# A change to a kernel

A Trainium2 kernel in Tile. Each change is traced through the code before it is run; then its result is given, and at the end why.

## The inputs

The reference program's inputs, by name, type and shape:

~~~text
L0_attn_x: float32 [1, 2048, 512]
L0_attn_w_qkv: float32 [1536, 512]
L0_attn_b_qkv: float32 [1536]
L0_attn_w_out: float32 [512, 512]
L0_attn_b_out: float32 [512]
L0_ffn_gate_W_packed: int32 [4096, 256]
L0_ffn_gate_scales: float32 [4096, 16]
L0_ffn_up_W_packed: int32 [4096, 256]
L0_ffn_up_scales: float32 [4096, 16]
L0_ffn_down_W_packed: int32 [512, 2048]
L0_ffn_down_scales: float32 [512, 128]
~~~

## The kernel

This version passes the check below. Parts that the changes do not touch are left out, as marked.

~~~python
import math
from contextlib import ExitStack
import concourse.bass as bass
import concourse.tile as tile
from concourse import mybir
from concourse.masks import make_identity
from concourse._compat import with_exitstack
F32 = mybir.dt.float32
F16 = mybir.dt.float16
BF16 = mybir.dt.bfloat16
U32 = mybir.dt.uint32
I32 = mybir.dt.int32
AF = mybir.ActivationFunctionType
ALU = mybir.AluOpType
AX = mybir.AxisListType
P = 128
S = 2048
D = 512
H = 16
HD = 32
NT = S // P
NB = S // 512
NG = 8
NPAIR = H // 2
NQ = H // 4
EPS = 1e-5
STARTS = (0, 4, 12, 24)
MASKED = -1e30
@with_exitstack
def macaron_kernel(ctx: ExitStack, tc: tile.TileContext, x, packed, scales, wqk, bqk, wv, bv, wo, bo, out):
    nc = tc.nc
    PSUM = bass.MemoryType.PSUM
    const = ctx.enter_context(tc.tile_pool(name="const", bufs=1))
    res = ctx.enter_context(tc.tile_pool(name="res", bufs=1))
    small = ctx.enter_context(tc.tile_pool(name="small", bufs=2))
    store = ctx.enter_context(tc.tile_pool(name="store", bufs=1, space=bass.MemoryType.DRAM))
    ps_one = ctx.enter_context(tc.tile_pool(name="ps_one", bufs=7, space=PSUM))
    ps_acc = ctx.enter_context(tc.tile_pool(name="ps_acc", bufs=1, space=PSUM))
    xpair = [res.tile([P, 2, D], F32, tag=f"x{t}", name=f"x{t}") for t in range(NT // 2)]
    xs = [xpair[t // 2][:, t % 2, :] for t in range(NT)]
    def load_x(tb):
        for t in range(4 * tb, 4 * tb + 4):
            nc.sync.dma_start(out=xs[t], in_=x[t * P : (t + 1) * P, :])
    load_x(0)
    ident = const.tile([P, P], F32, tag="ident", name="ident")
    make_identity(nc, ident)
    eps = const.tile([P, 1], F32, tag="eps", name="eps")
    nc.gpsimd.memset(eps, EPS)
    ones_b = const.tile([P, P], BF16, tag="ones_b", name="ones_b")
    nc.gpsimd.memset(ones_b, 1.0)
    identb = const.tile([P, P], BF16, tag="identb", name="identb")
    make_identity(nc, identb)
    mask_f = const.tile([P, P], F32, tag="mask_f", name="mask_f")
    nc.gpsimd.memset(mask_f, 0.0)
    nc.gpsimd.affine_select(
        out=mask_f, in_=mask_f, compare_op=ALU.is_ge, fill=MASKED, base=0, pattern=[[-1, P]], channel_multiplier=1
    )
    mask_b = const.tile([P, P], BF16, tag="mask_b", name="mask_b")
    nc.gpsimd.tensor_copy(mask_b, mask_f)
    def norm_steps(phase, tb, t_out, temp, on_act=False):
        nm = f"{phase}_{tb}"
        mv = small.tile([P, 4, 2], F32, tag="mv", name=f"mv_{nm}")
        rstd = small.tile([P, 4], F32, tag="rstd", name=f"rstd_{nm}")
        nbias = small.tile([P, 4], F32, tag="nbias", name=f"nbias_{nm}")
        def moments(i):
            st = small.tile([P, 6], F32, tag="st", name=f"st_{nm}_{i}")
            nc.vector.bn_stats(out=st, in_=xs[4 * tb + i])
            nc.vector.bn_aggr(out=mv[:, i, :], in_=st)
        def stats(i):
            moments(i)
            moments(i + 1)
            if i == 2:
                nc.scalar.activation(rstd, mv[:, :, 1], AF.Sqrt, bias=eps)
                nc.vector.reciprocal(rstd, rstd)
                if on_act:
                    nc.vector.scalar_tensor_tensor(nbias, mv[:, :, 0], -1.0, rstd, ALU.mult, ALU.mult)
        xn = [None] * 4
        def normalize(i):
            xn[i] = temp(f"xn_{nm}_{i}")
            if on_act:
                nc.scalar.activation(xn[i], xs[4 * tb + i], AF.Identity, bias=nbias[:, i : i + 1], scale=rstd[:, i : i + 1])
            else:
                nc.vector.tensor_scalar(
                    xn[i], xs[4 * tb + i], mv[:, i, 0:1], rstd[:, i : i + 1], ALU.subtract, ALU.mult
                )
        def transpose(i):
            xnv = xn[i].rearrange("t (jc p b) -> t jc b p", jc=2, b=2)
            pt = ps_one.tile([P, 4, P], F32, tag="one", name=f"pt_{nm}_{i}")
            for k in range(4):
                nc.tensor.transpose(pt[:, k, :], xnv[:, k // 2, k % 2, :], ident)
            nc.scalar.copy(t_out[:, :, i * P : (i + 1) * P], pt)
        steps = [lambda i=i: stats(i) for i in (0, 2)]
        for i in range(5):
            if i < 4:
                steps.append(lambda i=i: normalize(i))
            if i > 0:
                steps.append(lambda i=i: transpose(i - 1))
        return steps
    def x_transposed(phase, tb):
        return res.tile([P, 4, 512], F32, tag=f"xT{tb}", name=f"xT_{phase}_{tb}")
    kept = {}
    def ffn(phase, finish, behind, ready=()):
        with tc.tile_pool(name=f"w{phase}", bufs=1) as wp, tc.tile_pool(name=f"dq{phase}", bufs=1) as dq, tc.tile_pool(
            name=f"act{phase}", bufs=1
        ) as ap:
            def load_codes(m, g, h):
                nm = f"{phase}_{m}_{g}_{h}"
                pk = dq.tile([P, 512], I32, tag="pk", name=f"pk_{nm}", bufs=2)
                sc = dq.tile([P, 512], F32, tag="sc", name=f"sc_{nm}", bufs=2)
                if m < 2:
                    cols = slice(256 * h, 256 * h + 256)
                    nc.sync.dma_start(out=pk.rearrange("p (c n) -> p c n", c=2), in_=packed[m][g][:, :, cols])
                    for c in range(2):
                        nc.sync.dma_start(
                            out=sc[:, bass.ts(c, 256)],
                            in_=scales[m][g, c][:, cols].unsqueeze(1).to_broadcast([8, 16, 256]),
                        )
                else:
                    nc.sync.dma_start(out=pk, in_=packed[m][g][:, h, :])
                    nc.sync.dma_start(out=sc, in_=scales[m][g, h].unsqueeze(1).to_broadcast([8, 16, 512]))
                return pk, sc
            def dequant_steps(m, g, h, pk, sc, dest):
                nm = f"{phase}_{m}_{g}_{h}"
                w = pk.bitcast(U32)
                mag = dq.tile([P, 512], U32, tag="mag", name=f"mag_{nm}")
                val = dq.tile([P, 512, 2], F16, tag="val", name=f"val_{nm}")
                f16 = mag.bitcast(F16)
                v16 = val.rearrange("p n b -> p (n b)")
                v32 = v16.bitcast(U32)
                tsc, stt = nc.vector.tensor_scalar, nc.vector.scalar_tensor_tensor
                def scaled(b):
                    o, v, s = dest(b), val[:, :, b], sc
                    if m < 2:
                        v, s = [t.rearrange("p (i n) -> p i n", i=4) for t in (v, s)]
                    else:
                        v, s = [t.rearrange("p (h n) -> p h n", h=2) for t in (v, s)]
                    stt(o, v, 0.25, s, ALU.mult, ALU.mult)
                return [
                    lambda: tsc(mag, w, 9, 0x0E00, ALU.logical_shift_left, ALU.bitwise_and),
                    lambda: stt(mag, w, 21, mag, ALU.logical_shift_left, ALU.bitwise_or),
# ... lines 141 to 143 left out
                    lambda: tsc(v16, f16, 2.0, -4.0, ALU.mult, ALU.add),
                    lambda: nc.vector.tensor_tensor(v16, f16, v16, ALU.min),
                    lambda: stt(v32, w, 0x80008000, v32, ALU.bitwise_and, ALU.bitwise_or),
                    lambda: scaled(0),
                    lambda: scaled(1),
                ]
            def keep(key, w):
                kept[key] = store.tile(list(w.shape), F32, tag=f"kept_{key}", name=f"kept_{key}")
                nc.sync.dma_start(out=kept[key], in_=w)
            class Rows:
                def __init__(self, g, h):
                    self.w = wp.tile([P, 2, 7, 2, P], F32, tag="w", name=f"w_{phase}_{g}_{h}", bufs=2)
                    self.g, self.h = g, h
                    self.codes = [None, None]
                    if phase == 2:
                        nc.sync.dma_start(out=self.w, in_=kept[g, h])
                def load(self, m):
                    self.codes[m] = load_codes(m, self.g, self.h)
                def steps(self, m):
                    w = self.w[:, m]
                    a11, a21, a12, a22, s3, s2, s4 = [w[:, i] for i in range(7)]
                    eng = nc.gpsimd
                    return dequant_steps(
                        m, self.g, self.h, *self.codes[m],
                        lambda b: w[:, :4, b, :],
                    ) + [
                        lambda: eng.tensor_tensor(s3, a11, a21, ALU.subtract),
                        lambda: eng.tensor_tensor(a21, a21, a22, ALU.add),
                        lambda: eng.tensor_tensor(s2, a21, a11, ALU.subtract),
                        lambda: eng.tensor_tensor(s4, a12, s2, ALU.subtract),
                    ]
                def keep(self):
                    keep((self.g, self.h), self.w)
                def factors(self, m):
                    a11, s1, a12, a22, s3, s2, s4 = [self.w[:, m, i] for i in range(7)]
                    return [None, a11, a12, s4, a22, s1, s2, s3]
            xT, xsum = {}, {}
            def token_sums(tp, eng):
                b1, b2 = xT[2 * tp], xT[2 * tp + 1]
                t = xsum[tp] = wp.tile([P, 3, 2, 512], F32, tag=f"xsum{tp}", name=f"xsum_{phase}_{tp}")
                b11, b21, b12, b22 = b1[:, 0:2, :], b1[:, 2:4, :], b2[:, 0:2, :], b2[:, 2:4, :]
                t3, t2, t4 = [t[:, i] for i in range(3)]
                return [
                    lambda: eng.tensor_tensor(t3, b22, b12, ALU.subtract),
                    lambda: eng.tensor_tensor(b12, b12, b11, ALU.subtract),
                    lambda: eng.tensor_tensor(t2, b22, b12, ALU.subtract),
                    lambda: eng.tensor_tensor(t4, b21, t2, ALU.subtract),
                ]
            def token_factors(tp):
                b1, b2, t = xT[2 * tp], xT[2 * tp + 1], xsum[tp]
                b11, b21, t1, b22 = b1[:, 0:2, :], b1[:, 2:4, :], b2[:, 0:2, :], b2[:, 2:4, :]
                t3, t2, t4 = [t[:, i] for i in range(3)]
                return [None, b11, b21, b22, t4, t1, t2, t3]
            background = []
            def pump(n):
                for _ in range(min(n, len(background))):
                    background.pop(0)()
            def product(ps, a, b):
                for j in range(2):
                    nc.tensor.matmul(ps, lhsT=a[:, j, :], rhs=b[:, j, :], start=(j == 0), stop=(j == 1))
            stt, tt = nc.vector.scalar_tensor_tensor, nc.vector.tensor_tensor
            ORDER = (1, 2, 6, 7, 5, 4, 3)
            def slot(g, rows, tp, sums, fill, rate):
                b = token_factors(tp)
                inter = [
                    ap.tile(
                        [P, 2, 512], F32, tag=f"i{rows.h}_{tb}" if rows.h == 0 else f"i1_{tb % 2}",
                        name=f"inter_{phase}_{g}_{rows.h}_{tb}",
                    )
                    for tb in (2 * tp, 2 * tp + 1)
                ]
                gate = {}
                def gelu(cell, c):
                    nc.scalar.activation(c, c, AF.Gelu_apprx_tanh)
                    gate[cell] = c
                def gated(cell, c):
                    tt(inter[cell % 10 - 1][:, cell // 10 - 1, :], gate[cell], c, ALU.mult)
                for m, done in ((0, gelu), (1, gated)):
                    a = rows.factors(m)
                    nm = f"{phase}_{g}_{rows.h}_{tp}"
                    names = ("pg", "pu")
                    def temp(k, bufs=2):
                        return ap.tile([P, 512], F32, tag=k, name=f"{k}_{m}_{nm}", bufs=bufs)
                    for i in ORDER:
                        ps = ps_one.tile([P, 512], F32, tag="one", name=f"{names[m]}{i}_{nm}")
                        product(ps, a[i], b[i])
                        if i == 1:
                            u2 = temp("u2", 1)
                            nc.scalar.copy(u2, ps)
                        elif i == 2:
                            c11 = temp("c11")
                            tt(c11, ps, u2, ALU.add)
                            done(11, c11)
                        elif i == 6:
                            tt(u2, ps, u2, ALU.add)
                        elif i == 7:
                            u3 = temp("u3")
                            tt(u3, ps, u2, ALU.add)
                        elif i == 5:
                            u4 = temp("u4")
                            nc.scalar.copy(u4, ps)
                            c22 = temp("c22")
                            tt(c22, ps, u3, ALU.add)
                            nc.gpsimd.tensor_tensor(u4, u4, u2, ALU.add)
                            done(22, c22)
                        elif i == 4:
                            tt(u3, ps, u3, ALU.add)
                            done(21, u3)
                        else:
                            tt(u4, ps, u4, ALU.add)
                            done(12, u4)
                        pump(rate)
                        if sums:
                            sums.pop(0)()
                        if fill:
                            fill.pop(0)()
                return inter
            def down_pieces(g, tp, wd, inter):
                (i0a, i0b), (i1a, i1b) = inter
                s = ap.tile([P, 3, 2, 512], F32, tag="s", name=f"s_{phase}_{g}_{tp}")
                s3, s2, s4 = [s[:, i] for i in range(3)]
                eng, parts = (nc.gpsimd, 2) if phase == 1 else (nc.vector, 1)
                sums = []
                for q in range(parts):
                    cols = bass.ts(q, 512 // parts)
                    a11, a21, a12, a22, d3, d2, d4 = [t[:, :, cols] for t in (i0a, i0b, i1a, i1b, s3, s2, s4)]
                    sums += [
                        lambda o=d3, x=a11, y=a21: eng.tensor_tensor(o, x, y, ALU.subtract),
                        lambda o=a21, x=a21, y=a22: eng.tensor_tensor(o, x, y, ALU.add),
                        lambda o=d2, x=a21, y=a11: eng.tensor_tensor(o, x, y, ALU.subtract),
                        lambda o=d4, x=a12, y=d2: eng.tensor_tensor(o, x, y, ALU.subtract),
                    ]
                a = [None, i0a, i1a, s4, i1b, i0b, s2, s3]
                b11, t1, b21, b22, t3, t2, t4 = [wd[:, i] for i in range(7)]
                b = [None, b11, b21, b22, t4, t1, t2, t3]
                u = {}
                def piece(i, q):
                    nm = f"{phase}_{g}_{tp}_{q}"
                    ps = ps_one.tile([P, 2, 256], F32, tag="one", name=f"po{i}_{nm}")
                    for j in range(2):
                        for k in range(2):
                            nc.tensor.matmul(
                                ps[:, j, :], lhsT=a[i][:, k, bass.ts(2 * q + j, P)], rhs=b[i][:, k, :],
                                start=(k == 0), stop=(k == 1),
                            )
                    x1, x2 = xpair[4 * tp + q], xpair[4 * tp + 2 + q]
                    x11, x12, x21, x22 = [x_[:, :, h : h + 256] for x_ in (x1, x2) for h in (0, 256)]
                    def from_bank(dst, other):
                        stt(dst, ps, 0.5, other, ALU.mult, ALU.add)
                    def add(dst, other):
                        nc.gpsimd.tensor_tensor(dst, dst, other, ALU.add)
                    def copied(key, bufs):
                        u[key, q] = ap.tile([P, 2, 256], F32, tag=f"d{key}", name=f"d{key}_{nm}", bufs=bufs)
                        nc.scalar.mul(u[key, q], ps, 0.5)
                    if i == 1:
                        copied(2, 2)
                    elif i == 2:
                        from_bank(x11, x11)
                        add(x11, u[2, q])
                    elif i == 4:
                        from_bank(x21, x21)
                    elif i == 6:
                        from_bank(u[2, q], u[2, q])
                    elif i == 5:
                        copied(4, 1)
                        from_bank(x22, x22)
                        add(u[4, q], u[2, q])
                    elif i == 7:
                        from_bank(u[2, q], u[2, q])
                        add(x21, u[2, q])
                        add(x22, u[2, q])
                    else:
                        from_bank(u[4, q], u[4, q])
                        add(x12, u[4, q])
                        if g == NG - 1:
                            for t0 in (8 * tp + 2 * q, 8 * tp + 4 + 2 * q):
                                for t in (t0, t0 + 1):
                                    finish(t)
                order = [(i, q) for q in range(2) for i in (1, 2, 4)] + [(i, q) for q in range(2) for i in (6, 5, 7, 3)]
                return sums, [lambda i=i, q=q: piece(i, q) for i, q in order]
            def down_steps(wd, g):
                steps = []
                for c in range(2):
                    steps += dequant_steps(2, g, c, *load_codes(2, g, c), lambda b, c=c: wd[:, 2 * c : 2 * c + 2, b, :])
                b11, b12, b21, b22, t3, t2, t4 = [wd[:, i] for i in range(7)]
                eng = nc.gpsimd
                return steps + [
                    lambda: eng.tensor_tensor(t3, b22, b12, ALU.subtract),
                    lambda: eng.tensor_tensor(b12, b12, b11, ALU.subtract),
                    lambda: eng.tensor_tensor(t2, b22, b12, ALU.subtract),
                    lambda: eng.tensor_tensor(t4, b21, t2, ALU.subtract),
                ]
            def run(steps):
                for f in steps:
                    f()
            def normed(nm):
                return ap.tile([P, D], F32, tag="u3", name=nm, bufs=2)
            rows = Rows(0, 0)
            if phase == 1:
                rows.load(0)
                load_x(1)
                rows.load(1)
                load_x(2)
                load_x(3)
            for tb in range(NB):
                xT[tb] = ready[tb] if tb < len(ready) else x_transposed(f"f{phase}", tb)
            norms = [norm_steps(f"f{phase}", tb, xT[tb], normed) if tb >= len(ready) else [] for tb in range(NB)]
            run(norms[0])
            if phase == 1:
                run(rows.steps(0))
            run(norms[1] + token_sums(0, nc.vector))
            if phase == 1:
                run(rows.steps(1))
            background += norms[2] + norms[3] + token_sums(1, nc.gpsimd)
            fill = ([], [])
            for g in range(NG):
                second = Rows(g, 1)
                if phase == 1:
                    for m in range(2):
                        second.load(m)
                    for m in range(2):
                        background += second.steps(m)
                    rows.keep()
                first = [slot(g, rows, 0, *fill, 2 if g > 0 else 4)]
                pump(1 << 30)
                wd = wp.tile([P, 7, 2, 256], F32, tag="wd", name=f"wd_{phase}_{g}")
                if phase == 1:
                    background += down_steps(wd, g)
                    second.keep()
                else:
                    nc.sync.dma_start(out=wd, in_=kept[g])
                first.append(slot(g, rows, 1, [], [], 1))
                last = [slot(g, second, 0, [], [], 1)]
                pump(1 << 30)
                fill = down_pieces(g, 0, wd, [first[0], last[0]])
                if g + 1 < NG:
                    rows = Rows(g + 1, 0)
                    if phase == 1:
                        for m in range(2):
                            rows.load(m)
                            background += rows.steps(m)
                if phase == 1:
                    keep(g, wd)
                last.append(slot(g, second, 1, *fill, 2))
                pump(1 << 30)
                fill = down_pieces(g, 1, wd, [first[1], last[1]])
            run(fill[0])
            steps = behind(normed)
            for i, piece in enumerate(fill[1]):
                piece()
                if i > 1:
                    run(steps[:2])
                    del steps[:2]
            run(steps)
    def attention(xT, xT_f):
        with tc.tile_pool(name="aw", bufs=1) as aw, tc.tile_pool(name="qk", bufs=1) as qkp, tc.tile_pool(
            name="pp", bufs=3
        ) as pp, tc.tile_pool(name="an", bufs=2) as an:
            wqk_sb = aw.tile([P, 2, 4, P], F32, tag="wqk", name="wqk_0")
            nc.sync.dma_start(out=wqk_sb, in_=wqk[0])
            wv_sb = aw.tile([P, 4, D], F32, tag="wv", name="wv_sb")
            bv_sb = aw.tile([P, D], F32, tag="bv", name="bv_sb")
            bqk_sb = aw.tile([P, 2, NQ], F32, tag="bqk", name="bqk_sb")
            bo_sb = aw.tile([P, D], F32, tag="bo", name="bo_sb")
            wo_sb = aw.tile([P, 4, D], F32, tag="wo", name="wo_sb")
            nc.sync.dma_start(out=bqk_sb, in_=bqk)
            nc.sync.dma_start(out=wv_sb, in_=wv)
            nc.sync.dma_start(out=bv_sb, in_=bv.partition_broadcast(P))
            nc.sync.dma_start(out=wo_sb, in_=wo)
            nc.sync.dma_start(out=bo_sb, in_=bo.partition_broadcast(P))
            qT = [qkp.tile([P, S], F32, tag=f"qT{i}", name=f"qT{i}") for i in range(2)]
            kT = [qkp.tile([P, S], F32, tag=f"kT{i}", name=f"kT{i}") for i in range(2)]
            mrow = qkp.tile([P, S], BF16, tag="mrow", name="mrow")
            split = [qkp.tile([P, 4, 64], BF16, tag=f"split{i}", name=f"split{i}") for i in range(2)]
            for t in split:
                nc.gpsimd.memset(t, 0.0)
            dens = [qkp.tile([P, 512], F32, tag=f"den{i}", name=f"den{i}") for i in range(2)]
            for t in dens:
                nc.gpsimd.memset(t, 1.0)
            vaug = qkp.tile([P, NT, NPAIR // 2, 3 * HD], F32, tag="vaug", name="vaug")
            for t in range(NT):
                nc.gpsimd.memset(vaug[:, t, :, HD : 2 * HD], 1.0)
            def normed(nm):
                return an.tile([P, D], F32, tag="both", name=nm)
            norms = []
            for tb in (2, 3):
                xT.append(x_transposed("a", tb))
                norms += norm_steps("a", tb, xT[tb], normed, True)
            def project_qk(u):
                w = wqk_sb
                if u > 0:
                    w = aw.tile([P, 2, 4, P], F32, tag="wqk", name=f"wqk_{u}")
                    nc.sync.dma_start(out=w, in_=wqk[u])
                def piece(tb, j):
                    ps = ps_one.tile([P, 512], F32, tag="one", name=f"pqk_{u}_{j}_{tb}")
                    for k in range(4):
                        nc.tensor.matmul(ps, lhsT=w[:, j, k, :], rhs=xT[tb][:, k, :], start=(k == 0), stop=(k == 3))
                    bias = bqk_sb[:, j, u : u + 1]
                    if j == 0 or u == 0:
                        nc.scalar.activation((qT, kT)[j][u % 2][:, bass.ts(tb, 512)], ps, AF.Identity, bias=bias)
                    else:
                        nc.vector.tensor_scalar(kT[u % 2][:, bass.ts(tb, 512)], ps, bias, None, ALU.add)
                return [lambda tb=tb, j=j: piece(tb, j) for tb in range(NB) for j in range(2)]
            def project_v(half):
                def piece(t2):
                    ps = ps_one.tile([P, 2, 256], F32, tag="one", name=f"pv_{half}_{t2}")
                    for i in range(2):
                        t = 2 * t2 + i
                        for k in range(4):
                            nc.tensor.matmul(
                                ps[:, i, :],
                                lhsT=xT[t // 4][:, k, (t % 4) * P : (t % 4 + 1) * P],
                                rhs=wv_sb[:, k, bass.ts(half, 256)],
                                start=(k == 0),
                                stop=(k == 3),
                            )
                    for i in range(2):
                        nc.vector.tensor_tensor(
                            vaug[:, 2 * t2 + i, :, :].rearrange("p h (b d) -> p h b d", d=HD)[:, :, ::2, :],
                            ps[:, i, :].rearrange("p (h b d) -> p h b d", b=2, d=HD),
                            bv_sb[:, bass.ts(half, 256)].rearrange("p (h b d) -> p h b d", b=2, d=HD),
                            ALU.add,
                        )
                return [lambda t2=t2: piece(t2) for t2 in range(NT // 2)]
            def project_out(u):
                def piece(t):
                    po = ps_one.tile([P, 512], F32, tag="one", name=f"pp_{u}_{t}")
                    nc.tensor.matmul(
                        po, lhsT=attnT[u][:, bass.ts(t, P)], rhs=wo_sb[:, u, :], start=True, stop=True
                    )
                    nc.vector.tensor_tensor(xs[t], po, xs[t], ALU.add)
                return [lambda t=t: piece(t) for t in range(NT)]
            def quadrant(p, a):
                r = 2 * (p % 2) + a
                return slice(HD * r, HD * r + HD)
            later, divisions = [], []
            pending, avs = [], [None]
            def run_later(now):
                while later and later[0][0] <= now:
                    later.pop(0)[1]()
            def maxima(p):
                q, k = qT[(p // 2) % 2], kT[(p // 2) % 2]
                for g in range(NB):
                    parts = an.tile([P, 2, 4, g + 1], F32, tag=f"parts{g}", name=f"parts_{p}_{g}")
                    steps = [(i, kb) for i in range(4) for kb in range(g)] + [(i, g) for i in (3, 2, 1, 0)]
                    for i, kb in steps:
# ... lines 490 to 492 left out
                        def matmuls(a):
                            r = quadrant(p, a)
                            ps[a] = ps_one.tile([P, 512], F32, tag="one", name=f"pm_{p}_{g}_{i}_{kb}_{a}")
                            nc.tensor.matmul(
                                ps[a][:, :n], lhsT=q[r, bass.ts(4 * g + i, P)], rhs=k[r, kb * 512 : kb * 512 + n],
                                start=True, stop=not on_pe,
                            )
                        def mask():
                            if on_pe:
                                for a in range(2):
                                    nc.tensor.matmul(ps[a][:, n - P : n], lhsT=identb, rhs=mask_b, start=False, stop=True)
                        def rest(now):
                            for a in range(2):
                                if kb == g and not on_pe:
                                    own = ps[a][:, n - P : n]
                                    nc.vector.tensor_tensor(own, own, mask_f, ALU.add)
                                nc.vector.tensor_reduce(parts[:, a, i, kb : kb + 1], ps[a][:, :n], AX.X, ALU.max)
                            if i == 0 and kb == g:
                                finish(now)
                        def finish(now):
                            nmax = an.tile([P, 2, 4], F32, tag="nmax", name=f"nmax_{p}_{g}")
# ... lines 514 to 516 left out
                            for j in range(3):
                                piece = sp.rearrange("p i (a c) -> p a i c", c=HD)[:, :, :, j]
                                nc.gpsimd.tensor_copy(piece, left)
                                if j < 2:
                                    nxt = an.tile([P, 2, 4], F32, tag=f"left{j}", name=f"left{j}_{p}_{g}")
                                    nc.gpsimd.tensor_tensor(nxt, left, piece, ALU.subtract)
                                    left = nxt
                            def rows(g=g, sp=sp):
                                h = slice(64 * (p % 2), 64 * (p % 2) + 64)
                                row = ps_one.tile([P, 512], BF16, tag="one", name=f"row_{p}_{g}")
                                for b in range(4):
                                    nc.tensor.transpose(row[h, bass.ts(b, P)], sp[:, b, :], identb)
                                nc.scalar.copy(mrow[h, bass.ts(g, 512)], row[h, :])
# ... lines 530 to 532 left out
            def attend(p):
                q, k, m = qT[(p // 2) % 2], kT[(p // 2) % 2], mrow
                if p % 2 == 0:
                    attnT[p // 2] = an.tile([P, S], F32, tag="attnT", name=f"attnT_{p // 2}", bufs=3)
                dst = attnT[p // 2]
                def values(g, c, off, pt):
                    if c == 0:
                        avs[0] = ps_acc.tile([P, 512], F32, tag="acc", name=f"av_{p}_{g}")
# ... lines 541 to 549 left out
                    if c == 4 * g + 3:
                        both = an.tile([P, 512], F32, tag="both", name=f"both_{p}_{g}")
# ... lines 552 to 556 left out
                        def chunk(j):
                            nc.vector.reciprocal(rc[:, bass.ts(j, P)], rc[:, bass.ts(j, P)])
                            for a in range(2):
                                v = slice(3 * HD * a, 3 * HD * a + HD)
                                nc.gpsimd.tensor_tensor(
                                    dst[quadrant(p, a), bass.ts(4 * g + j, P)],
                                    both[v, bass.ts(j, P)], rc[v, bass.ts(j, P)], ALU.mult,
                                )
                        divisions.extend([None] * 2 + [lambda j=j: chunk(j) for j in range(4)])
                for g in range(NB):
                    for c in range(4 * g + 4):
                        off = max(0, c - 4 * g) * P
                        ps = [None, None]
                        def maxrows(a):
                            r = quadrant(p, a)
                            ps[a] = ps_one.tile([P, 512], F32, tag="one", name=f"ps_{p}_{g}_{c}_{a}")
                            nc.tensor.matmul(
                                ps[a][:, off:],
                                lhsT=ones_b[r.start : r.start + 3, :],
                                rhs=m[r.start : r.start + 3, g * 512 + off : (g + 1) * 512],
                                start=True, stop=False,
                            )
                        def matmuls(a):
                            r = quadrant(p, a)
                            nc.tensor.matmul(
                                ps[a][:, off:],
                                lhsT=k[r, bass.ts(c, P)],
                                rhs=q[r, g * 512 + off : (g + 1) * 512],
                                start=False, stop=True,
                            )
                        def rest():
                            pt = pp.tile([P, 2, 512], F32, tag="pt", name=f"pt_{p}_{g}_{c}")
# ... lines 589 to 609 left out
            def spread(*lists):
                out = [[] for _ in range(NB)]
                for pieces in lists:
                    n = len(pieces) // NB
                    for g in range(NB):
                        out[g] += pieces[n * g : n * g + n]
                return out
            def block_of(n):
                return max(g for g in range(NB) if STARTS[g] <= n)
            def after_step(diagonal, fill, masks):
                nonlocal now
                now += 1
                run_later(now)
                if divisions and not (divisions[0] and diagonal and masks):
                    step = divisions.pop(0)
                    if step:
                        step()
                if diagonal:
                    for _ in range(-(-len(fill[0]) // fill[1])):
                        fill[0].pop(0)()
                    fill[1] -= 1
            qk, v = project_qk(0), project_v(0)
            for piece in qk[:4]:
                piece()
                for step in norms[:3]:
                    step()
                del norms[:3]
            fill = qk[4:6] + v[:2] + qk[6:8] + v[2:]
            for n, (matmuls, mask, rest, diagonal) in enumerate(maxima(0)):
                for a in range(2):
                    matmuls(a)
# ... lines 641 to 643 left out
                run_later(now)
                for step in norms[:2]:
                    step()
                del norms[:2]
                if n >= 4 and (n - STARTS[block_of(n)]) % (block_of(n) + 1) == 0:
                    fill.pop(0)()
            assert not fill
            plan = {
                0: lambda: spread(project_qk(1)),
                2: lambda: spread(project_qk(2)),
                3: lambda: spread(project_out(0)),
                4: lambda: spread(project_v(1)[2:] + [lambda: None] * 2, project_qk(3)),
                5: lambda: spread(project_out(1)),
            }
            for p in range(NPAIR):
                fills = plan[p]() if p in plan else [[] for _ in range(NB)]
                if p == 4:
                    for piece in project_v(1)[:2]:
                        piece()
                extra = {}
                if p + 1 == NPAIR:
                    o2, o3 = project_out(2), project_out(3)
                    fills = [o2[:4], o2[4:8], o2[8:12] + o3[:4], o2[12:] + o3[8:12]]
                    for i in range(4):
                        extra.setdefault(STARTS[3] + 1 + 2 * i, []).append(o3[4 + i])
                    for tb in range(2):
                        xT_f.append(x_transposed("f2", tb))
                        steps = norm_steps(
                            "f2", tb, xT_f[tb], lambda nm: an.tile([P, D], F32, tag="xn", name=nm)
                        )
                        for i, step in enumerate(steps):
                            extra.setdefault(STARTS[3] + (2 + i if tb == 0 else 9 + i // 2), []).append(step)
                ahead = maxima(p + 1) if p + 1 < NPAIR else iter(())
                for n, (maxrows, matmuls, rest, diagonal) in enumerate(attend(p)):
                    if n in STARTS:
                        fill = [fills[STARTS.index(n)], 4]
                    if p == 0 and n < NT:
                        nc.gpsimd.tensor_tensor(xs[n], xs[n], bo_sb, ALU.add)
                    other = next(ahead, None)
                    for a in range(2):
                        maxrows(a)
# ... lines 685 to 691 left out
                    rest()
                    after_step(diagonal, fill, other is not None)
                    for step in extra.get(n, ()):
                        step()
            assert not later
            while pending:
                pending.pop(0)()
            for step in divisions:
                if step:
                    step()
            for piece in o3[12:]:
                piece()
    xT_a = []
    def norms_behind(temp):
        steps = []
        for tb in range(2):
            xT_a.append(x_transposed("a", tb))
            steps += norm_steps("a", tb, xT_a[tb], temp)
        return steps
    ffn(1, lambda t: None, norms_behind)
    xT_f = []
    attention(xT_a, xT_f)
    ffn(2, lambda t: nc.sync.dma_start(out=out[t * P : (t + 1) * P, :], in_=xs[t]), lambda temp: [], xT_f)
def kernel(
    L0_attn_x,
    L0_attn_w_qkv,
    L0_attn_b_qkv,
    L0_attn_w_out,
    L0_attn_b_out,
    L0_ffn_gate_W_packed,
    L0_ffn_gate_scales,
    L0_ffn_up_W_packed,
    L0_ffn_up_scales,
    L0_ffn_down_W_packed,
    L0_ffn_down_scales,
):
    import numpy as np
    import concourse.bacc as bacc
    from concourse.bass_utils import run_bass_kernel_spmd
    def rows(w):
        return np.asarray(w).reshape(NG, 2, P, 2, -1)
    def codes(w):
        return rows(w).reshape(NG, 2, P, 2, 2, P).transpose(0, 5, 4, 1, 3, 2).reshape(NG, P, 2, 512)
    def blocks(s):
        return rows(s).reshape(NG, 2, P, 2, 2, 8).transpose(0, 4, 5, 1, 3, 2).reshape(NG, 2, 8, 512)
    wqkv, bqkv = np.asarray(L0_attn_w_qkv), np.asarray(L0_attn_b_qkv)
    layout = {
        "x": np.asarray(L0_attn_x).reshape(S, D),
        "gate_codes": codes(L0_ffn_gate_W_packed),
        "gate_scales": blocks(L0_ffn_gate_scales),
        "up_codes": codes(L0_ffn_up_W_packed),
        "up_scales": blocks(L0_ffn_up_scales),
        "down_codes": np.asarray(L0_ffn_down_W_packed).T.reshape(NG, 2, P, D).transpose(0, 2, 1, 3),
        "down_scales": np.asarray(L0_ffn_down_scales).T.reshape(NG, 2, 8, D),
        "wqk": wqkv[: 2 * D].reshape(2, NQ, P, 2, P, 2).transpose(1, 4, 0, 3, 5, 2).reshape(NQ, P, 2, 4, P),
        "bqk": bqkv[: 2 * D].reshape(2, NQ, P).transpose(2, 0, 1),
        "wv": wqkv[2 * D :].reshape(D, 2, P, 2).transpose(2, 1, 3, 0).reshape(P, 4, D),
        "bv": bqkv[2 * D :],
        "wo": np.asarray(L0_attn_w_out).T.reshape(4, P, D).transpose(1, 0, 2),
        "bo": np.asarray(L0_attn_b_out),
    }
    nc = bacc.Bacc("TRN2", target_bir_lowering=False, num_devices=1)
    arrays, t = {}, {}
    for name, a in layout.items():
        a = np.ascontiguousarray(a)
        arrays[f"in_{name}"] = a
        t[name] = nc.dram_tensor(f"in_{name}", a.shape, mybir.dt.from_np(a.dtype), kind="ExternalInput").ap()
    out = nc.dram_tensor("out_0", (S, D), F32, kind="ExternalOutput").ap()
    names = ("gate", "up", "down")
    with tile.TileContext(nc) as tc:
        with tc.manual_schedule():
            macaron_kernel(
                tc, t["x"], [t[f"{n}_codes"] for n in names], [t[f"{n}_scales"] for n in names],
                t["wqk"], t["bqk"], t["wv"], t["bv"], t["wo"], t["bo"], out,
            )
    r = run_bass_kernel_spmd(nc, [arrays], core_ids=[0])
    return r.results[0]["out_0"].reshape(1, S, D)
~~~

## The check

Each version is built for the chip and then run in the instruction-level simulator with its race detector on. The run must end, and the outputs must be finite and agree with the reference within bounds. A version can fail by a data race, a semaphore race, a deadlock, NaN or inf, wrong values, a read of memory that it has not written, or a refusal by the build. The simulator fills memory that was never written with NaN and refuses most reads of bytes that still belong to an earlier tile. Tile gives a tile its slot at its first write; tiles of one tag take their slots in the order in which the code first writes them, while other ready work may be reordered; a deadlock over slots is found when the kernel is built.

## Change 1, to the kernel above

~~~diff
--- before.py
+++ after.py
@@ -36,6 +36,9 @@
     store = ctx.enter_context(tc.tile_pool(name="store", bufs=1, space=bass.MemoryType.DRAM))
     ps_one = ctx.enter_context(tc.tile_pool(name="ps_one", bufs=7, space=PSUM))
     ps_acc = ctx.enter_context(tc.tile_pool(name="ps_acc", bufs=1, space=PSUM))
+    wts = ctx.enter_context(tc.tile_pool(name="wts", bufs=2))
+    def weights(nm):
+        return wts.tile([P, 7 * 512], F32, tag="w", name=nm)
     xpair = [res.tile([P, 2, D], F32, tag=f"x{t}", name=f"x{t}") for t in range(NT // 2)]
     xs = [xpair[t // 2][:, t % 2, :] for t in range(NT)]
     def load_x(tb):
@@ -96,10 +99,18 @@
             if i > 0:
                 steps.append(lambda i=i: transpose(i - 1))
         return steps
+    def paced(first, second):
+        a, b = [s[:2] + [s[2], s[3], s[5], s[7]] + [s[4], s[6], s[8], s[9]] for s in (first, second)]
+        (a0, a1, *a), (b0, b1, *b) = a, b
+        an, at, bn, bt = a[:4], a[4:], b[:4], b[4:]
+        return [
+            [a0], [a1], [b0, an[0]], [b1, an[1], at[0]], [an[2], at[1]], [an[3], at[2]],
+            [bn[0], at[3]], [bn[1], bt[0]], [bn[2], bt[1]], [bn[3], bt[2]], [bt[3]],
+        ]
     def x_transposed(phase, tb):
         return res.tile([P, 4, 512], F32, tag=f"xT{tb}", name=f"xT_{phase}_{tb}")
     kept = {}
-    def ffn(phase, finish, behind, ready=()):
+    def ffn(phase, finish, behind, loads, ready=(), first_w=None):
         with tc.tile_pool(name=f"w{phase}", bufs=1) as wp, tc.tile_pool(name=f"dq{phase}", bufs=1) as dq, tc.tile_pool(
             name=f"act{phase}", bufs=1
         ) as ap:
@@ -151,12 +162,13 @@
                 kept[key] = store.tile(list(w.shape), F32, tag=f"kept_{key}", name=f"kept_{key}")
                 nc.sync.dma_start(out=kept[key], in_=w)
             class Rows:
-                def __init__(self, g, h):
-                    self.w = wp.tile([P, 2, 7, 2, P], F32, tag="w", name=f"w_{phase}_{g}_{h}", bufs=2)
+                def __init__(self, g, h, w=None):
+                    self.flat = weights(f"w_{phase}_{g}_{h}") if w is None else w
+                    self.w = self.flat.rearrange("p (m i c n) -> p m i c n", m=2, i=7, c=2)
                     self.g, self.h = g, h
                     self.codes = [None, None]
-                    if phase == 2:
-                        nc.sync.dma_start(out=self.w, in_=kept[g, h])
+                    if phase == 2 and w is None:
+                        nc.sync.dma_start(out=self.flat, in_=kept[g, h])
                 def load(self, m):
                     self.codes[m] = load_codes(m, self.g, self.h)
                 def steps(self, m):
@@ -173,7 +185,7 @@
                         lambda: eng.tensor_tensor(s4, a12, s2, ALU.subtract),
                     ]
                 def keep(self):
-                    keep((self.g, self.h), self.w)
+                    keep((self.g, self.h), self.flat)
                 def factors(self, m):
                     a11, s1, a12, a22, s3, s2, s4 = [self.w[:, m, i] for i in range(7)]
                     return [None, a11, a12, s4, a22, s1, s2, s3]
@@ -203,7 +215,8 @@
                     nc.tensor.matmul(ps, lhsT=a[:, j, :], rhs=b[:, j, :], start=(j == 0), stop=(j == 1))
             stt, tt = nc.vector.scalar_tensor_tensor, nc.vector.tensor_tensor
             ORDER = (1, 2, 6, 7, 5, 4, 3)
-            def slot(g, rows, tp, sums, fill, rate):
+            def slot(g, rows, tp, sums, fill, rate, groups=()):
+                groups = list(groups)
                 b = token_factors(tp)
                 inter = [
                     ap.tile(
@@ -253,6 +266,8 @@
                             tt(u4, ps, u4, ALU.add)
                             done(12, u4)
                         pump(rate)
+                        if groups:
+                            run(groups.pop(0))
                         if sums:
                             sums.pop(0)()
                         if fill:
@@ -338,42 +353,64 @@
                     f()
             def normed(nm):
                 return ap.tile([P, D], F32, tag="u3", name=nm, bufs=2)
-            rows = Rows(0, 0)
+            for tb in range(NB):
+                xT[tb] = ready[tb] if tb < len(ready) else x_transposed(f"f{phase}", tb)
+            norms = [
+                norm_steps(f"f{phase}", tb, xT[tb], normed, True) if tb >= len(ready) else [] for tb in range(NB)
+            ]
+            rows = Rows(0, 0, first_w)
+            second = Rows(0, 1)
             if phase == 1:
                 rows.load(0)
                 load_x(1)
                 rows.load(1)
                 load_x(2)
                 load_x(3)
-            for tb in range(NB):
-                xT[tb] = ready[tb] if tb < len(ready) else x_transposed(f"f{phase}", tb)
-            norms = [norm_steps(f"f{phase}", tb, xT[tb], normed) if tb >= len(ready) else [] for tb in range(NB)]
-            run(norms[0])
-            if phase == 1:
-                run(rows.steps(0))
-            run(norms[1] + token_sums(0, nc.vector))
-            if phase == 1:
-                run(rows.steps(1))
-            background += norms[2] + norms[3] + token_sums(1, nc.gpsimd)
+                run(norms[0][:2])
+                gate, up = rows.steps(0), rows.steps(1)
+                run(gate[:4])
+                run(norms[0][2:])
+                run(gate[4:])
+                run(norms[1][:2])
+                run(up[:4])
+                run(norms[1][2:])
+                run(up[4:10])
+                run(token_sums(0, nc.vector))
+                run(up[10:])
+                for m in range(2):
+                    second.load(m)
+                    background += second.steps(m)
+                rows.keep()
+            else:
+                run(token_sums(0, nc.vector))
+            last_norms = paced(norms[2], norms[3])
+            sums = token_sums(1, nc.gpsimd if phase == 1 else nc.vector)
+            last_norms[-1].append(sums[0])
+            last_norms += [[s] for s in sums[1:]]
             fill = ([], [])
             for g in range(NG):
-                second = Rows(g, 1)
-                if phase == 1:
-                    for m in range(2):
-                        second.load(m)
-                    for m in range(2):
-                        background += second.steps(m)
-                    rows.keep()
-                first = [slot(g, rows, 0, *fill, 2 if g > 0 else 4)]
-                pump(1 << 30)
+                if g == 0:
+                    first = [slot(g, rows, 0, *fill, 2)]
+                    pump(1 << 30)
+                    last = [slot(g, second, 0, [], [], 0, last_norms)]
+                else:
+                    second = Rows(g, 1)
+                    if phase == 1:
+                        for m in range(2):
+                            second.load(m)
+                            background += second.steps(m)
+                        rows.keep()
+                    first = [slot(g, rows, 0, *fill, 2)]
+                    pump(1 << 30)
                 wd = wp.tile([P, 7, 2, 256], F32, tag="wd", name=f"wd_{phase}_{g}")
                 if phase == 1:
                     background += down_steps(wd, g)
                     second.keep()
                 else:
                     nc.sync.dma_start(out=wd, in_=kept[g])
-                first.append(slot(g, rows, 1, [], [], 1))
-                last = [slot(g, second, 0, [], [], 1)]
+                first.append(slot(g, rows, 1, [], [], 1 if g > 0 else 2))
+                if g > 0:
+                    last = [slot(g, second, 0, [], [], 1)]
                 pump(1 << 30)
                 fill = down_pieces(g, 0, wd, [first[0], last[0]])
                 if g + 1 < NG:
@@ -384,36 +421,34 @@
                             background += rows.steps(m)
                 if phase == 1:
                     keep(g, wd)
+                if g + 1 == NG:
+                    loads()
                 last.append(slot(g, second, 1, *fill, 2))
                 pump(1 << 30)
                 fill = down_pieces(g, 1, wd, [first[1], last[1]])
             run(fill[0])
-            steps = behind(normed)
-            for i, piece in enumerate(fill[1]):
+            groups = behind(normed)
+            for piece in fill[1]:
                 piece()
-                if i > 1:
-                    run(steps[:2])
-                    del steps[:2]
-            run(steps)
-    def attention(xT, xT_f):
+                if groups:
+                    run(groups.pop(0))
+            for group in groups:
+                run(group)
+    def attention(xT, xT_f, wqk_wv, next_w):
         with tc.tile_pool(name="aw", bufs=1) as aw, tc.tile_pool(name="qk", bufs=1) as qkp, tc.tile_pool(
             name="pp", bufs=3
         ) as pp, tc.tile_pool(name="an", bufs=2) as an:
-            wqk_sb = aw.tile([P, 2, 4, P], F32, tag="wqk", name="wqk_0")
-            nc.sync.dma_start(out=wqk_sb, in_=wqk[0])
-            wv_sb = aw.tile([P, 4, D], F32, tag="wv", name="wv_sb")
-            bv_sb = aw.tile([P, D], F32, tag="bv", name="bv_sb")
+            wqk_sb, wv_sb, bv_sb = qkv_views(wqk_wv)
+            wo_bo = weights("wo_bo")
+            wo_sb = wo_bo[:, : 4 * D].rearrange("p (u n) -> p u n", u=4)
+            bo_sb = wo_bo[:, 4 * D : 5 * D]
+            mrow = wo_bo[:, 5 * D :].bitcast(BF16)
             bqk_sb = aw.tile([P, 2, NQ], F32, tag="bqk", name="bqk_sb")
-            bo_sb = aw.tile([P, D], F32, tag="bo", name="bo_sb")
-            wo_sb = aw.tile([P, 4, D], F32, tag="wo", name="wo_sb")
             nc.sync.dma_start(out=bqk_sb, in_=bqk)
-            nc.sync.dma_start(out=wv_sb, in_=wv)
-            nc.sync.dma_start(out=bv_sb, in_=bv.partition_broadcast(P))
             nc.sync.dma_start(out=wo_sb, in_=wo)
             nc.sync.dma_start(out=bo_sb, in_=bo.partition_broadcast(P))
             qT = [qkp.tile([P, S], F32, tag=f"qT{i}", name=f"qT{i}") for i in range(2)]
             kT = [qkp.tile([P, S], F32, tag=f"kT{i}", name=f"kT{i}") for i in range(2)]
-            mrow = qkp.tile([P, S], BF16, tag="mrow", name="mrow")
             split = [qkp.tile([P, 4, 64], BF16, tag=f"split{i}", name=f"split{i}") for i in range(2)]
             for t in split:
                 nc.gpsimd.memset(t, 0.0)
@@ -431,9 +466,6 @@
                 norms += norm_steps("a", tb, xT[tb], normed, True)
             def project_qk(u):
                 w = wqk_sb
-                if u > 0:
-                    w = aw.tile([P, 2, 4, P], F32, tag="wqk", name=f"wqk_{u}")
-                    nc.sync.dma_start(out=w, in_=wqk[u])
                 def piece(tb, j):
                     ps = ps_one.tile([P, 512], F32, tag="one", name=f"pqk_{u}_{j}_{tb}")
                     for k in range(4):
@@ -655,7 +687,13 @@
                 4: lambda: spread(project_v(1)[2:] + [lambda: None] * 2, project_qk(3)),
                 5: lambda: spread(project_out(1)),
             }
+            refill = {1: 2, 3: 3}
+            nc.sync.dma_start(out=wqk_sb, in_=wqk[1])
             for p in range(NPAIR):
+                if p in refill:
+                    nc.sync.dma_start(out=wqk_sb, in_=wqk[refill[p]])
+                if p == 5:
+                    next_w()
                 fills = plan[p]() if p in plan else [[] for _ in range(NB)]
                 if p == 4:
                     for piece in project_v(1)[:2]:
@@ -701,17 +739,26 @@
                     step()
             for piece in o3[12:]:
                 piece()
-    xT_a = []
+    xT_a, xT_f, early = [], [], {}
     def norms_behind(temp):
-        steps = []
         for tb in range(2):
             xT_a.append(x_transposed("a", tb))
-            steps += norm_steps("a", tb, xT_a[tb], temp)
-        return steps
-    ffn(1, lambda t: None, norms_behind)
-    xT_f = []
-    attention(xT_a, xT_f)
-    ffn(2, lambda t: nc.sync.dma_start(out=out[t * P : (t + 1) * P, :], in_=xs[t]), lambda temp: [], xT_f)
+        return paced(*[norm_steps("a", tb, xT_a[tb], temp, True) for tb in range(2)])
+    def qkv_views(t):
+        wqk_sb = t[:, : 2 * D].rearrange("p (j k n) -> p j k n", j=2, k=4)
+        return wqk_sb, t[:, 2 * D : 6 * D].rearrange("p (k n) -> p k n", k=4), t[:, 6 * D :]
+    def load_qkv():
+        early["qkv"] = t = weights("wqk_wv")
+        wqk_sb, wv_sb, bv_sb = qkv_views(t)
+        nc.sync.dma_start(out=wqk_sb, in_=wqk[0])
+        nc.sync.dma_start(out=wv_sb, in_=wv)
+        nc.sync.dma_start(out=bv_sb, in_=bv.partition_broadcast(P))
+    def load_first():
+        early["ffn"] = weights("w_2_0_0")
+        nc.sync.dma_start(out=early["ffn"], in_=kept[0, 0])
+    ffn(1, lambda t: None, norms_behind, load_qkv)
+    attention(xT_a, xT_f, early["qkv"], load_first)
+    ffn(2, lambda t: nc.sync.dma_start(out=out[t * P : (t + 1) * P, :], in_=xs[t]), lambda temp: [], lambda: None, xT_f, early["ffn"])
 def kernel(
     L0_attn_x,
     L0_attn_w_qkv,
~~~

### Trace

1. Hunks in order.
- `wts` pool, bufs=2, tag `w`: tiles [P, 3584] F32 (14336 B).
- `paced`: reorders two step lists into 11 groups.
- `ffn` gains `loads` and `first_w`.
- `Rows`: uses `flat` plus a rearranged view; `keep` stores `flat`.
- `slot`: runs one group per product.
- ffn start: norms move to ScalarE, `second` is hoisted, and g=0 runs rows/tp0, second/tp0, rows/tp1, second/tp1.
- ffn end: `loads()` at g=7; `behind` returns groups.
- attention: `wqk`, `wv`, `bv` are views of one `w` tile; `wo`, `bo`, `mrow` are views of another. `wqk` is refilled in place, and `next_w()` runs at p=5.
- Bottom: `load_qkv`, `load_first`, new calls.

2. Do the views fit? `"p (m i c n)"` with m=2, i=7, c=2 gives n=128, as before. wqk is 1024 columns = 2·4·128; wv is columns 1024..3071 = 4·512; bv is the last 512. In `wo_bo`: wo 2048, bo 512, leaving 1024 F32, which `bitcast(BF16)` turns into 2048 = S columns for `mrow`. Its byte offset is 10240, so it is aligned. `kept[g, h]` has shape [P, 3584] on both sides of its DMAs.

3. Space. ffn moves 2·14336 B from `wp` to `wts`. Attention loses 4096 (wqk) + 8192 (wv) + 2048 (bv) + 2048 (bo) + 8192 (wo) + 4096 (mrow) = 28672 B and carries `wts`, 28672 B. Growth is nil.

4. Tag `w`, slots by first write. Phase 1: w_1_0_0 takes one slot, w_1_0_1 the other. `Rows(1,0)` is first written by steps queued after `slot(0, rows, 1)`, the last reader of w_1_0_0. At g=7 `loads()` comes after `first.append(slot(g, rows, 1...` so wqk_wv takes the slot of w_1_7_0, whose matmuls and `keep` are already in the code. `wo_bo` takes the slot of w_1_7_1, last read by `slot(7, second, 1)`. No tile has an accessor after its successor's first write in phase 1.

5. Does `next_w()` at p=5 overtake wqk_wv? Its last readers are `project_qk(3)` and `project_v(1)`. Both are in `plan[4]`, with `project_v(1)[:2]` issued directly at p=4. `spread` gives each block 2+2 pieces, and `fill[1]` falls from 4 over four diagonal steps, emptying the list. All are issued in p=4. w_2_0_1 then needs the slot of `wo_bo`, whose last readers are `o3[12:]` and the mrow matmuls, all inside attention. `early["ffn"]` is set before the second `ffn` call evaluates it.

6. In-place refills. `wqk[1]` is loaded after `assert not fill`, so every `project_qk(0)` piece is already issued; `project_qk(1)` runs in p=0. `refill[1]=2` at p=1 precedes `project_qk(2)` in p=2; `refill[3]=3` at p=3 precedes `project_qk(3)` in p=4. Each rewrite is a write after reads of one tile, and Tile generates the semaphores for such dependencies. Data of the right u is present each time.

7. `paced`. Steps are 0,1 stats; 2 n0, 3 n1, 4 T0, 5 n2, 6 T1, 7 n3, 8 T2, 9 T3. The regrouping takes `[s[2], s[3], s[5], s[7]]` as normalizations and `[s[4], s[6], s[8], s[9]]` as transposes, which is right. Groups: a0; a1; b0,an0; b1,an1,at0; an2,at1; an3,at2; bn0,at3; bn1,bt0; bn2,bt1; bn3,bt2; bt3. Every transpose follows its normalization, and every normalization its second stats. `mv`, `rstd` and `nbias` have bufs=2, and two blocks are live. `nbias` is written under `if on_act` before use.

8. Does tag `u3` (bufs=2) deadlock in `slot(0, second, 0, [], [], 0, last_norms)`? `normed` draws from it too. Position 2: an0 takes a slot. Position 3: the slot's own u3 (m=0) takes the other, held as `gate[21]` until m=1, i=4 (position 12). Then an1 needs the slot of xn0, freed by at0, which stands after an1 in the code. at0's PE transposes need only xn0 and a `one` bank, so they can go first; an1 waits on ScalarE for them. The same holds for an2/at1 through bn3/bt2: one slot rotates. The ScalarE copy of each `pt` is not a reader of xn, so ScalarE waiting at the next normalization does not block the release.

9. The tightest point is position 10: the m=1 `u3` is first written at i=7 while m=0's u3 and xn_b3 hold both slots. The release needs bt3, in group 10, after that write. bt3 depends on bn3 (ScalarE) and a `one` bank. In tag order the bank of `pt_b3` follows ps7; of seven banks only ps7 must stay held until u3 is written, so one is available. Nothing before bt3 on PE waits for u3. bt3 completes, u3 gets its slot, and i=4 at position 12 releases m=0's. No cycle. The passing version met the same shape: at rate 4, its tb=3 normalizations came after u3 of m=0 with one slot left, n1 ahead of T0 in code; so taking whichever slot is free and letting ready PE work pass is needed there too.

10. Is tp=1 ready for its first reader? `last_norms` has 11 groups plus three more (`sums[0]` joins group 10), 14 in total, one for each of the slot's 14 products. `slot(0, rows, 1)` follows, so xT[2], xT[3] and xsum[1] are written first. In phase 2 `norms[0:2]` are empty and `paced` uses `norms[2]`, `norms[3]`.

11. Codes and background. `gate`/`up` slices cover each list once, with the gate finished before up's first `mag` write. `second.load` reuses `pk`/`sc` after both were consumed. The 28 or so steps drain in `slot(0, rows, 0)` at rate 2, with any left flushed by `pump(1 << 30)`, before `slot(0, second, 0)`. `down_steps` then loads its codes, and its steps drain in `slot(0, rows, 1)` at rate 2 plus the flush, before `down_pieces`. Some of dequant's lines are left out; their count does not matter because the slices partition the list.

12. `inter` at g=0: i0_0/1, i1_0/1, then i0_2/3 are distinct tags, and `down_pieces(0, 0)` still gets first[0] and last[0]. `slot(0, second, 1)` rewrites i1 only from position 8, while a[2] and a[4] are last read by pieces 4 and 5 of the fill.

13. Behind the end of ffn 1. `fill[1]` changes xpair 4..7 (tokens of tb 2, 3), while the norms read tb 0, 1, whose pieces finished in the last slot. The 11 groups fit among 14 pieces. No slot u3 remains live, so xn has both slots.

14. ScalarE operands: Identity with [P,1] bias and scale, SBUF to SBUF. The Trainium skill's ScalarE page gives `func(scale * in + bias)`, so x·rstd − mean·rstd equals the former result up to rounding.

15. Weighing: lifetimes, refills, shapes and space close. The riskiest access is the m=1 `u3` write at position 10, closed by `bt3`, whose transposes do not depend on it. Remaining doubt lies in slot handling around that rotation and in the partly unseen attention lines. The forecast is a pass.

Verdict before the run: it passes the check (chance of passing: 83 in 100).

### Result

The version passed the check.

## Why change 1 passed

A near version read memory that it had not written, or went out of bounds:

~~~text
RuntimeError: Attempt to read data for sbuf tensor xsum_1_1_306 (id: 71) accessed memory that's uninitialized
~~~

From that version to this one:

~~~diff
--- before.py
+++ after.py
@@ -384,5 +384,8 @@
             else:
                 run(token_sums(0, nc.vector))
-            last_norms = paced(norms[2], norms[3]) + [[s] for s in token_sums(1, nc.gpsimd)]
+            last_norms = paced(norms[2], norms[3])
+            sums = token_sums(1, nc.gpsimd if phase == 1 else nc.vector)
+            last_norms[-1].append(sums[0])
+            last_norms += [[s] for s in sums[1:]]
             fill = ([], [])
             for g in range(NG):
~~~

The easiest place to break was the group count for `last = [slot(g, second, 0, [], [], 0, last_norms)]`. A slot makes 2 passes of 7 products, and each product runs `if groups: run(groups.pop(0))`, so it takes 14 groups. It pops from its own copy, `groups = list(groups)`, and nothing runs what remains. `paced` returns 11 groups. This version adds `sums[0]` to the last with `last_norms[-1].append(sums[0])` and appends the other three sums, which makes 14.

The near version appended all four sums as separate groups: 11 + 4 = 15. The fifteenth was the last entry of `token_sums`, the write of `t4` from `b21` and `t2`. It was dropped, so the `t4` third of xsum[1] had no writer. `token_factors(1)` hands `t4` to the next slot as factor 4, whose product is issued late in `ORDER`. The message names `xsum_1_1_306` as uninitialized, which fits; the message does not name the reader, likely that matmul. The rule comes from the code (14 pops on a copied list) and from the message (a read of unwritten bytes is refused).

The trace in hindsight. The forecast was right. Step 10 decided it: "14 in total, one for each of the slot's 14 products". Recounted, 11 + 3 = 14 against 2 × 7, which is right. The closing step ranked the `u3` rotation as riskiest, while the near run broke on the group count that step 10 had closed.

No step that the verdict rests on proved false. Step 12 misnames one last reader: in phase 1 the eighth of the sums, `d4` from `a12`, still reads i1a (a[2]) at position 7, after piece 4 of the fill. That is still before the rewrite at position 8, so its conclusion holds.

Step 5 leans on four diagonal steps yielded by `attend`, partly left out. Step 11 leans on left-out lines of `dequant_steps`, though its slices partition any list. Steps 8 and 9 argue from builder scheduling; the pass settles that no slot deadlock is found there. It also settles the in-place `wqk_sb` refills and the `mrow` view in the simulator. A run on a chip: not run.

To carry over. When steps are handed to a loop that pops one group per trip from a copied list, count groups against trips: any group beyond the last trip is silently lost, and its output is left unwritten.
